# A change to a kernel

A Trainium2 kernel in raw Bass. Each change is traced through the code before it is run; then its result is given, and at the end why.

## The inputs

From the reference program:

~~~python
kernel_name = 'mk_seq_preln_d2_jaxref_r8_1499e8'
~~~

The reference program's inputs, by name, type and shape:

~~~text
L0_attn_hidden_states: float32 [4, 1024, 128]
L0_attn_wq: float32 [128, 128]
L0_attn_bq: float32 [128]
L0_attn_wk: float32 [128, 128]
L0_attn_bk: float32 [128]
L0_attn_wv: float32 [128, 128]
L0_attn_bv: float32 [128]
L0_attn_wo: float32 [128, 128]
L0_attn_bo: float32 [128]
L0_attn_wfq: float32 [128, 128]
L0_attn_bfq: float32 [128]
L0_attn_wfg: float32 [128, 128]
L0_attn_bfg: float32 [128]
L0_attn_up: float32 [16, 1, 8]
L0_attn_uz: float32 [16, 1, 8]
L0_ffn_gate_w: float32 [64, 128]
L0_ffn_gate_b: float32 [64]
L0_ffn_w1: float32 [64, 88, 128]
L0_ffn_w2: float32 [64, 128, 88]
L0_ffn_w3: float32 [64, 88, 128]
L0_ffn_ws1: float32 [176, 128]
L0_ffn_ws2: float32 [128, 176]
L0_ffn_ws3: float32 [176, 128]
L1_attn_ln1_g: float32 [128]
L1_attn_ln1_b: float32 [128]
L1_attn_wq: float32 [128, 128]
L1_attn_wk: float32 [128, 128]
L1_attn_wv: float32 [128, 128]
L1_attn_wo: float32 [128, 128]
L1_attn_bo: float32 [128]
L1_attn_ln2_g: float32 [128]
L1_attn_ln2_b: float32 [128]
L1_attn_w_ff1: float32 [128, 512]
L1_attn_b_ff1: float32 [512]
L1_attn_w_ff2: float32 [512, 128]
L1_attn_b_ff2: float32 [128]
L1_attn_w_d: float32 [128, 128]
L1_attn_b_d: float32 [128]
L1_ffn_router_w: float32 [8, 128]
L1_ffn_gate_w: float32 [8, 128, 256]
L1_ffn_gate_b: float32 [8, 256]
L1_ffn_up_w: float32 [8, 128, 256]
L1_ffn_up_b: float32 [8, 256]
L1_ffn_down_w: float32 [8, 256, 128]
L1_ffn_down_b: float32 [8, 128]
~~~

## The kernel

This version passes the check below. Parts that the changes do not touch are left out, as marked.

~~~python
from contextlib import ExitStack, contextmanager
import concourse.bass as bass
from concourse import mybir
F32 = mybir.dt.float32
F32R = mybir.dt.float32r
BF16 = mybir.dt.bfloat16
I32 = mybir.dt.int32
U32 = mybir.dt.uint32
ALU = mybir.AluOpType
ACT = mybir.ActivationFunctionType
X_AXIS = mybir.AxisListType.X
P = 128
D = 128
B, S = 4, 1024
# ... lines 15 to 18 left out
NG = H0 // GH
R = 32
EPS = 1e-5
START = 1
E1, F1 = 8, 256
LS = 1
TPS = (2 * B * S // LS - E1) // P + E1
SLOT = D + 2
# ... lines 27 to 30 left out
def stand_alone(eng):
    eng.nop(nofuse=True)
class Steps:
    def __init__(self, eng, sem, base=0, alone=False):
        self.eng, self.sem, self.base, self.alone, self.n = eng, sem, base, alone, 0
    def done(self, ins):
        ins.then_inc(self.sem, 1)
        self.n += 1
# ... lines 39 to 42 left out
    def do(self, ins):
        self.done(ins)
        self.settle()
def project_batches(nc, t, sem, ps):
    ctx = ExitStack()
    with ctx:
        def sb(name, shape, dt=F32):
            return ctx.enter_context(nc.sbuf_tensor(name, shape, dt))
# ... lines 51 to 59 left out
        half = sb("half", [P, TB])
        xn = sb("xn", [P, TB, D])
        xT = sb("xT", [P, S])
# ... lines 63 to 68 left out
        g2 = sb("g2", [P, TB, H0])
# ... lines 70 to 72 left out
        loaded, st_own, own, rst, trd, turned, xts, act, pe = (sem("p1_" + n) for n in (
            "loaded", "stat_steps", "dve_steps", "rstd_ready", "xn_ready", "xn_turned", "xn_copied",
            "act_steps", "pe_steps"))
        tok, evac = sem("p1_qkv_ready"), sem("p1_qkv_taken")
        halfs = sem("p1_half_ready")
        block = ctx.enter_context(nc.Block())
        @block.sync
        def _(sp):
            def rows(b, counter):
# ... lines 82 to 99 left out
        STAT_STEPS, DVE_STEPS = TB + 2, 9
# ... lines 101 to 180 left out
        def _(a):
            a.wait_ge(loaded, N_LOADED)
            def turned_rows(b):
                a.wait_ge(turned, b + 1)
                a.activation(xT[:], t["tp"][:], ACT.Copy).then_inc(xts, 1)
# ... lines 186 to 206 left out
        def _(e):
            e.wait_ge(loaded, N_LOADED)
            def turn(b):
                e.wait_ge(trd, b + 1)
                for i in range(TB):
                    last = e.transpose(t["tp"][:, i * P:(i + 1) * P], xn[:, i, :], t["ident"][:])
                last.then_inc(turned, 1)
# ... lines 214 to 281 left out
class Ring:
    BANKS = 3
    def __init__(self, events, after=None, b=None):
        self.events, self.after = sorted(events, key=lambda x: x[0]), after
# ... lines 286 to 297 left out
    def bank(self, n):
        return (self.at + n) % self.BANKS
    def full(self, n):
# ... lines 301 to 303 left out
    def before(self, n):
# ... lines 305 to 308 left out
def attend(nc, t, sem, ps):
    ctx = ExitStack()
    with ctx:
        def sb(name, shape, dt=F32):
            return ctx.enter_context(nc.sbuf_tensor(name, shape, dt))
# ... lines 314 to 337 left out
        block = ctx.enter_context(nc.Block())
# ... lines 339 to 392 left out
        def _(sp):
            for s in t["spent1"]:
                sp.sem_clear(s)
            rows = t["ybuf"].rearrange("(p n) d -> p (n d)", p=P)
# ... lines 397 to 403 left out
            W = zeros.shape[1]
# ... lines 405 to 420 left out
        def _(pool):
            def build(b, u):
                v = b * NG + u
                s = Steps(pool, pool_own, v * POOL_STEPS, alone=True)
                s.settle()
                pool.wait_ge(qk_copied, v * 4)
                stand_alone(pool)
                build_rows(pool, t, bass.ds(b * TB, TB), u, s)
            for u in range(1, NG):
                build(0, u)
            with pool.Fori(1, B) as b:
                for u in range(NG):
                    pool.wait_ge(pv_done, (b * NG + u - NG + 1) * STEPS)
                    build(b, u)
        @block.tensor
        def _(e):
            def event(b, ring, n):
# ... lines 438 to 440 left out
                bank = tp[ring.bank(n)]
# ... lines 442 to 445 left out
                else:
                    _, was, w, half = ring.events[m]
# ... lines 448 to 478 left out
            def score_step(b, n, first):
                g, hf, kt, pair = n // 32, n // 16 % 2, n // 2 % 8, n % 2
# ... lines 481 to 530 left out
        def _(a):
            def operands(b, ring, n):
                _, kind, u, c = ring.events[n]
                bank = tp[ring.bank(n)]
# ... lines 535 to 539 left out
                else:
                    dst = {"Q": qT, "K": kT}[kind][u % NG]
# ... lines 542 to 545 left out
            def body(b, first, last):
                ring = ring_of(b, first, last)
                turns = [n for n, x in enumerate(ring.events) if x[1] in "QKM"]
                for n in range(2 * BS):
                    k = n // 2
                    a.wait_ge(s_ready, b * 2 * BS + n + 1)
                    if n % 2 == 0 and (k >= 4 or not first):
                        a.wait_ge(pv_done, b * BS + k - 3)
                    a.activation(probs[:, n % SLOTS, :, :], scores[:, n % 2, :, :], ACT.Exp)\
                        .then_inc(p_ready, 1)
                    while turns and ring.events[turns[0]][0] < k + (1 if n % 2 else 0.5):
                        operands(b, ring, turns.pop(0))
                    if n % 2 == 0 and k % 8 == 1 and (k > 1 or not first):
                        context(b, k // 8 - 1)
                if last:
                    context(b, 2 * NG - 1)
# ... lines 562 to 566 left out
        def _(dve):
# ... lines 568 to 576 left out
            def event(b, ring, n):
                _, kind, u, at = ring.events[n]
                bank = tp[ring.bank(n)]
# ... lines 580 to 596 left out
            def body(b, first, last):
                ring = ring_of(b, first, last)
                for n in range(len(ring.events)):
                    event(b, ring, n)
# ... lines 601 to 605 left out
E0, K0, CAP, I0 = 64, 6, 64, 88
SI = 2 * I0
ROW = 2 * D
N_TOK = B * S
# ... lines 610 to 618 left out
        last = dve.tensor_scalar(out[:, k, :], src[:, tile, :], mv[:, 0, bass.ds(tile, 1)],
                                 mv[:, 1, bass.ds(tile, 1)], ALU.subtract, ALU.mult)
# ... lines 621 to 627 left out
    s.do(dve.scalar_tensor_tensor(out=tmp[:, 0, :], in0=tmp[:, 0, :], scalar=0.25, in1=tmp[:, 0, :],
                                  op0=ALU.mult, op1=ALU.mult))
    s.do(dve.tensor_tensor(mv[:, 1, :], tmp[:, 0, :], tmp[:, 1, :], ALU.add))
STATS_STEPS = 7
def output_projection(nc, t, sem, ps):
    ctx = ExitStack()
    with ctx:
        def sb(name, shape, dt=F32):
            return ctx.enter_context(nc.sbuf_tensor(name, shape, dt))
# ... lines 637 to 641 left out
        loaded, biased, taken, turned, turned_sb, proj, added, own, varr = (sem("p3_" + n) for n in (
            "loaded", "x_biased", "ctx_taken", "turned", "turned_copied", "projected", "added",
            "dve_steps", "var_ready"))
        block = ctx.enter_context(nc.Block())
        @block.sync
        def _(sp):
            for s in t["spent2"]:
                sp.sem_clear(s)
            for counter in (turned, added):
                sp.sem_inc(counter, START)
            sp.dma_start(wo[:], t["wo"]).then_inc(loaded, 16)
            sp.dma_start(bo[:], t["bo"].partition_broadcast(P)).then_inc(loaded, 16)
            load_weights(sp, t["w4"])
        @block.gpsimd
        def _(pool):
            pool.wait_ge(loaded, 32)
            with pool.Fori(0, NC) as c:
                pool.tensor_tensor(X[:, bass.ds(c * CH, CH), :], X[:, bass.ds(c * CH, CH), :],
                                   bo[:].unsqueeze(1).broadcast_to([P, CH, D]), ALU.add).then_inc(biased, 1)
            pool.wait_ge(own, STATS_STEPS)
            pool.tensor_tensor(mv[:, 1, :], mv[:, 1, :], t["neg_half"][:, 0:NT], ALU.pow).then_inc(varr, 1)
            pool.wait_ge(varr, 1)
        @block.scalar
        def _(a):
            def take(c, i):
                a.activation(ctile[:, i, :, :], att[:, bass.ds(c * CH, CH), :], ACT.Copy).then_inc(taken, 1)
            def body(c, i, first, last):
                if not last:
                    a.wait_ge(turned, START + c)
                    take(c + 1, 1 - i)
                a.wait_ge(turned, START + c + 1)
                a.activation(cT[:, i, :], ps[i][:], ACT.Copy).then_inc(turned_sb, 1)
            take(0, 0)
            chunks(a, body)
        @block.tensor
        def _(e):
            e.wait_ge(loaded, 32)
            def turn(c, i):
                e.wait_ge(taken, c + 1)
                for k in range(CH):
                    last = e.transpose(ps[i][:, k * P:(k + 1) * P], ctile[:, i, k, :], t["ident"][:])
                last.then_inc(turned, 1)
            def body(c, i, first, last_chunk):
                if not last_chunk:
                    turn(c + 1, 1 - i)
                e.wait_ge(turned_sb, c + 1)
                if not first:
                    e.wait_ge(added, START + c - 1)
                for k in range(CH):
                    last = e.matmul(ps[2 + i][:, k * D:(k + 1) * D], cT[:, i, k * P:(k + 1) * P], wo[:],
                                    start=True, stop=True)
                last.then_inc(proj, 1)
            turn(0, 0)
            chunks(e, body)
        @block.vector
        def _(dve):
# ... lines 698 to 700 left out
            def body(c, i, first, last):
                dve.wait_ge(proj, c + 1)
                dve.wait_ge(biased, c + 1)
                xc = X[:, bass.ds(c * CH, CH), :]
                dve.tensor_tensor(xc, xc, ps[2 + i][:].rearrange("p (k d) -> p k d", k=CH),
                                  ALU.add).then_inc(added, 1)
                if not first:
                    dve.wait_ge(added, START + c)
                    statistics(c - 1)
            chunks(dve, body)
            dve.wait_ge(added, START + NC)
# ... lines 712 to 714 left out
def load_weights(sp, w):
    for dst, src in w["transfers"]:
        sp.dma_start(dst, src).then_inc(w["loaded"], 16)
# ... lines 718 to 725 left out
def gate_and_shared(nc, t, sem, ps):
    ctx = ExitStack()
    with ctx:
        def sb(name, shape, dt=F32):
            return ctx.enter_context(nc.sbuf_tensor(name, shape, dt))
# ... lines 731 to 741 left out
        silu = sb("silu", [I0, 2 * CH * P])
        hid = sb("hid", [I0, 2, 2 * CH * P])
        X, mv, keys = t["X"], t["mv"], t["keys"]
        (pool_own, norm, turned, turned_sb, up, sil, hrd, down, gat, ex, own, kt, stored, ysum) = (
            sem("p4_" + n) for n in ("pool_steps", "x_normed", "turned", "turned_copied", "up_done", "silu_done",
                                     "hidden_ready", "down_done", "gate_done", "exp_done", "dve_steps",
                                     "keys_turned", "rows_stored", "z_added"))
        block = ctx.enter_context(nc.Block())
        rows = t["rows"].rearrange("(c k p) r -> c p k r", k=CH, p=P)
        DVE_STEPS, POOL_CHUNK = 6 + 3 * CH, 3
        FIRST = 1
        @block.sync
        def _(sp):
            for counter in (stored, hrd, ysum, kt, t["keys_in"]):
                sp.sem_inc(counter, START)
            with sp.Fori(0, NC // 2) as c2:
                for i in range(2):
                    c = 2 * c2 + i
                    sp.wait_ge(own, FIRST + (c + 1) * DVE_STEPS)
                    sp.dma_start(rows[c], xrow[:, i, :, :]).then_inc(stored, 16)
            sp.wait_ge(stored, START + 16 * NC)
        @block.gpsimd
        def _(pool):
# ... lines 765 to 767 left out
            def body(c, i, first, last):
                s = Steps(pool, pool_own, c * POOL_CHUNK, alone=True)
                score = xrow[:, i, :, D:D + E0]
                pool.wait_ge(own, FIRST + c * DVE_STEPS + 4)
                stand_alone(pool)
                s.do(pool.tensor_tensor(score, score, bc(den[:, i, :]), ALU.mult))
                s.do(pool.tensor_tensor(sel[:], score, gb[:].unsqueeze(1).broadcast_to([P, CH, E0]),
                                        ALU.add))
                pool.wait_ge(own, FIRST + c * DVE_STEPS + 6 + 2 * CH)
                stand_alone(pool)
                if not first:
                    pool.wait_ge(kt, START + c)
                    stand_alone(pool)
                s.do(pool.tensor_tensor(keyrow[:], mask[:], bc(tokv[:, bass.ds(c * CH, CH)]), ALU.mult))
                assert s.n == POOL_CHUNK
            chunks(pool, body)
        @block.scalar
        def _(a):
            def exponentials(c, i):
                a.wait_ge(own, FIRST + c * DVE_STEPS + 2)
                a.activation(xrow[:, i, :, D:D + E0], sc[:], ACT.Exp).then_inc(ex, 1)
            def body(c, i, first, last):
                a.wait_ge(up, c + 1)
                a.wait_ge(hrd, START + c)
                a.activation(silu[:], t["bank23"][0:I0, :], ACT.Silu).then_inc(sil, 1)
                if not last:
                    exponentials(c + 1, 1 - i)
            exponentials(0, 0)
            chunks(a, body)
        @block.tensor
        def _(e):
            e.wait_ge(loaded, LOADED)
            def turn(c, i):
                e.wait_ge(norm, c + 1)
                for k in range(CH):
                    last = e.transpose(ps[0][:, k * P:(k + 1) * P], xrow[:, i, k, 0:D], t["ident"][:])
                last.then_inc(turned, 1)
            def gate(c, i, first=False):
                e.wait_ge(turned_sb, c + 1)
                if not first:
                    e.wait_ge(own, FIRST + (c - 1) * DVE_STEPS + 2)
# ... lines 809 to 813 left out
            def turn_keys(c):
                e.wait_ge(pool_own, (c + 1) * POOL_CHUNK)
                e.wait_ge(t["keys_in"], START + c)
# ... lines 817 to 820 left out
            def down_rows(c, i):
                e.wait_ge(hrd, START + c + 1)
                e.wait_ge(ysum, START + c)
                for k in range(CH):
                    for f in range(2):
                        last = e.matmul(ps[6][:, k * D:(k + 1) * D],
                                        hid[:, i, f * CH * P + k * P:f * CH * P + (k + 1) * P],
                                        ws2[:, f, :], start=(f == 0), stop=(f == 1))
                last.then_inc(down, 1)
            def body(c, i, first, last_chunk):
                e.wait_ge(turned_sb, c + 1)
                e.wait_ge(hrd, START + c)
# ... lines 833 to 836 left out
                last.then_inc(up, 1)
# ... lines 838 to 851 left out
        def _(dve):
# ... lines 853 to 857 left out
            def turned_rows(c, i):
                dve.wait_ge(turned, c + 1)
                dve.tensor_copy(xnT[:, i, :], ps[0][:]).then_inc(turned_sb, 1)
# ... lines 861 to 888 left out
            def ranks(c, i):
                s = Steps(dve, own, FIRST + c * DVE_STEPS + 6 + 2 * CH, alone=True)
                s.settle()
                for k in range(CH):
                    s.done(dve.tensor_tensor_scan(xrow[:, i, k, D + E0:ROW], mask[:, k, :], zero[:],
                                                  0.0, ALU.add, ALU.add))
                assert 6 + 2 * CH + s.n == DVE_STEPS
            def hidden(c, i):
                dve.wait_ge(sil, c + 1)
                dve.tensor_tensor(hid[:, i, :], silu[:], t["bank45"][0:I0, :], ALU.mult).then_inc(hrd, 1)
            def finish(c):
                dve.wait_ge(kt, START + c + 1)
                dve.tensor_copy(keys[:, bass.ds(c * CH * P, CH * P)], ps[7][0:E0, :])\
                    .then_inc(t["keys_in"], 1)
                dve.wait_ge(down, c + 1)
                xc = X[:, bass.ds(c * CH, CH), :]
                dve.tensor_tensor(xc, xc, ps[6][:].rearrange("p (k d) -> p k d", k=CH),
                                  ALU.add).then_inc(ysum, 1)
            def body(c, i, first, last):
                sums(c, i)
                if not last:
                    if not first:
                        dve.wait_ge(stored, START + 16 * c)
                    normalise(c + 1, 1 - i)
                picks(c, i)
                if not last:
                    turned_rows(c + 1, 1 - i)
# ... lines 916 to 926 left out
            turned_rows(0, 0)
            logits(0, 0)
            chunks(dve, body)
            dve.wait_ge(t["keys_in"], START + NC)
def pick_slots(nc, t, sem, ps):
    ctx = ExitStack()
    with ctx:
        def sb(name, shape, dt=F32):
            return ctx.enter_context(nc.sbuf_tensor(name, shape, dt))
        half = N_TOK // 2
        fold = sb("fold", [P, half])
        work = sb("work", [P, half])
        first = sb("firstk", [P, CAP])
        both = sb("bothk", [E0, 2 * CAP])
        both2 = sb("bothk2", [E0, 2 * CAP])
        found = sb("found", [E0, CAP])
        keys, slotv = t["keys"], t["slotv"]
        own, turned = sem("p5_dve_steps"), sem("p5_turned")
# ... lines 945 to 950 stand in the diff
        @block.gpsimd
        def _(pool):
            t["w7"]["do_split"](pool)
        @block.vector
        def _(dve):
            s = Steps(dve, own)
            s.done(dve.tensor_copy(fold[0:E0, :], keys[:, 0:half]))
            s.do(dve.tensor_copy(fold[E0:P, :], keys[:, half:N_TOK]))
            def largest(out, a, b):
                for r in range(CAP // 8):
                    s.do(dve.max(out[:, r * 8:(r + 1) * 8], a[:]))
                    s.do(dve.match_replace(b[:], out[:, r * 8:(r + 1) * 8], a[:], 0.0))
                    a, b = b, a
            largest(first, fold, work)
            s.done(dve.tensor_copy(both[:, 0:CAP], first[0:E0, :]))
            s.do(dve.tensor_copy(both[:, CAP:2 * CAP], first[E0:P, :]))
            largest(found, both, both2)
            dve.wait_ge(turned, 1)
            v = ps[0][0:CAP, 0:E0].rearrange("p (j o) -> p j o", o=2)
            s.done(dve.tensor_copy(slotv[0:CAP, :], v[:, :, 0]))
            s.do(dve.tensor_copy(slotv[CAP:P, :], v[:, :, 1]))
            s.do(dve.tensor_scalar(t["tok"][:], slotv[:], -1.0, float(N_TOK), ALU.mult, ALU.add))
            s.do(dve.tensor_scalar(t["gidx"][:], t["tok"][:], float(N_TOK - 1), None, ALU.min))
            s.do(dve.tensor_scalar(t["full"][:], slotv[:], 0.0, None, ALU.is_gt))
            t["pick_steps"] = s.n
        @block.tensor
# ... lines 977 to 1158 stand in the diff
def expert_weights(nc, t, sb, sem):
    NF = F1 // P
    w = {}
    for n in ("high", "low"):
        w[n] = sb("gateup7" + n, [P, E1 * 2 * F1], F32R)
    w["down"] = sb("down7", [P, E1 * NF * D])
    w["loaded"], w["split_high"], w["split"] = (sem("w7_" + n) for n in ("loaded", "high_parts", "low_parts"))
    def load(sp):
        for i, n in enumerate(("gate_w1", "up_w1")):
            sp.dma_start(w["raw"][:, :, i, :], t[n].rearrange("e d f -> d e f")).then_inc(w["loaded"], 16)
        sp.dma_start(w["down"][:].rearrange("p (m d) -> p m d", d=D),
                     t["down_w1"].rearrange("e (n p) d -> p (e n) d", p=P)).then_inc(w["loaded"], 16)
    def split(pool):
        pool.wait_ge(w["loaded"], 48)
        raw = w["raw"][:].rearrange("p e w f -> p (e w f)")
        HALF = E1 * F1
        for i in range(2):
            h = slice(i * HALF, (i + 1) * HALF)
            pool.tensor_copy(w["high"][:, h], raw[:, h]).then_inc(w["split_high"], 1)
        pool.wait_ge(w["split_high"], 2)
        for i in range(2):
            h = slice(i * HALF, (i + 1) * HALF)
# ... lines 1181 to 1185 left out
def linear_weights(t, sb, sem):
    shapes = {"wk": [P, D], "wqv": [P, 2 * D], "wo": [P, D], "bo": [P, D], "block32": [P, D], "ln": [P, 2]}
    w = {n: sb("l1_" + n, shape) for n, shape in shapes.items()}
# ... lines 1189 to 1195 left out
def combine_and_attend(nc, t, sem, ps):
    ctx = ExitStack()
    with ctx:
        def sb(name, shape, dt=F32):
            return ctx.enter_context(nc.sbuf_tensor(name, shape, dt))
        CB = TB // CH
        assert CB == 2
        W, YB = CH * P, 4
# ... lines 1204 to 1206 left out
        yk = sb("yk", [P, YB, CH, K0 * D])
# ... lines 1208 to 1220 left out
        ld = [sem(f"p7_rows_loaded_{i}") for i in range(YB)]
        summed, xs, stat, own, rst, xo_r, h_r, biased = (sem("p7_" + n) for n in (
# ... lines 1223 to 1225 left out
        turned, kmm, qvm, q_turned, e_turned, ctx_done, applied, projected = (sem("p8_" + n) for n in (
# ... lines 1227 to 1231 left out
        block = ctx.enter_context(nc.Block())
# ... lines 1233 to 1239 left out
        def _(sp):
            for c in range(NC):
                if c >= YB:
                    sp.wait_ge(summed, c - YB + 1)
                sp.dma_start(yk[:, c % YB, :, :], y[c]).then_inc(ld[c % YB], 16)
        @block.gpsimd
        def _(pool):
            pool.wait_ge(ld8, LOADED)
            for i in range(NC + 4):
# ... lines 1249 to 1254 left out
                if there(i):
                    pool.wait_ge(own, (i + 1) * DEV_STEPS)
# ... lines 1257 to 1266 left out
        def _(e):
            e.wait_ge(ld8, LOADED)
            def sum_rows(c):
                e.wait_ge(ld[c % YB], 16 * (c // YB + 1))
# ... lines 1271 to 1276 left out
            def turn(c):
                e.wait_ge(h_r, c + 1)
                if c >= 2:
                    e.wait_ge(q_copied, c - 1)
                for k in range(CH):
                    last = e.transpose(ps[4][:, k * P:(k + 1) * P], h[:, c % 2, k, :], t["ident"][:])
                last.then_inc(turned, 1)
# ... lines 1284 to 1350 left out
        def _(a):
# ... lines 1352 to 1359 left out
            def copy_h(c):
                a.wait_ge(turned, c + 1)
                a.activation(hT[:, c % 2, :], ps[4][:], ACT.Identity, bias=lncol[:, 1:2],
                             scale=lncol[:, 0:1]).then_inc(h_copied, 1)
            def copy_k(c):
                a.wait_ge(kmm, c + 1)
                a.activation(kT[:, c // CB % 2, cols(c)], ps[1][:], ACT.Copy).then_inc(k_copied, 1)
# ... lines 1367 to 1374 left out
            def copy_q(c):
                a.wait_ge(q_turned, c + 1)
                a.activation(qT[:, c // CB % 2, cols(c)], ps[4][:], ACT.Copy).then_inc(q_copied, 1)
# ... lines 1378 to 1385 left out
            def copy_applied(b):
                a.wait_ge(applied, b + 1)
                a.activation(aT[:], t["bank67"], ACT.Copy).then_inc(a_copied, 1)
# ... lines 1389 to 1406 left out
        def _(dve):
            dve.wait_ge(ld8, LOADED)
            def add_rows(c):
                dve.wait_ge(summed, c + 1)
                xc = X[:, tiles(c), :]
                dve.tensor_tensor(xc, xc, ps[0][:].rearrange("p (k d) -> p k d", k=CH),
                                  ALU.add).then_inc(xs, 1)
# ... lines 1414 to 1465 left out
            def add(b):
                dve.wait_ge(projected, b + 1)
                dve.wait_ge(biased, (b + 1) * CB)
                for c in range(CB):
                    xc = XO[:, b * TB + c * CH:b * TB + (c + 1) * CH, :]
                    dve.tensor_tensor(xc, xc, ps[6 + c][:].rearrange("p (k d) -> p k d", k=CH),
                                      ALU.add).then_inc(added, 1)
# ... lines 1473 to 1519 left out
def feed_and_experts(nc, t, sem, ps):
    ctx = ExitStack()
    with ctx:
        def sb(name, shape, dt=F32):
            return ctx.enter_context(nc.sbuf_tensor(name, shape, dt))
        NF = FF // P
        W = 2 * F1
        RB, XB, YB = 4, 4, 4
        CPS, LIST = NC // LS, N_TOK // LS
        wf1, wf2, wd, lncol, bf1, bf2, bd, ld = (t["w9"][n] for n in ("wf1", "wf2", "wd", "ln", "bf1", "bf2",
                                                                      "bd", "loaded"))
        LOADED = 16 * len(t["w9"]["transfers"])
        rw, before, ones, slot0, tok2, tilenum, fills, biases, ld10 = (t["w10"][n] for n in (
# ... lines 1533 to 1542 left out
        rows = sb("slotrows", [P, RB, CH, SLOT])
# ... lines 1544 to 1559 left out
        xg = sb("xg7", [P, XB, SLOT])
        xh, xl = sb("xh7", [P, 2, P], F32R), sb("xl7", [P, 2, P], F32R)
        sil, hid, hidT = (sb(n, [P, 2, F1]) for n in ("sil7", "hid7", "hidT7"))
        yo, dest = sb("yo7", [P, YB, D]), sb("dest7", [P, 2 * YB], I32)
        nrm, turned, hts, f1, gl, xoturned, xots, d1, xs, stat, own, rst, xb_r = (
# ... lines 1565 to 1578 left out
        xturned, xhs, xls, up, sl, hd, hturned, hTs, dn, yo_r, dest_r = (sem("p11_" + n) for n in (
# ... lines 1580 to 1583 left out
        block = ctx.enter_context(nc.Block())
# ... lines 1585 to 1628 left out
        def _(pool):
# ... lines 1630 to 1643 left out
            def send(c, k):
# ... lines 1645 to 1647 left out
                for a in range(2):
                    pool.indirect_dma_start(
                        out=t["slots"],
                        out_offset=bass.IndirectOffsetOnAxis(ap=slot[:, c * CH + k, a:a + 1], axis=0),
                        in_=rows[:, c % RB, k, :], in_offset=None).then_inc(scat[c % RB], 16)
            def result_out(n):
# ... lines 1654 to 1656 left out
                pool.indirect_dma_start(
                    out=t["ypair"],
                    out_offset=bass.IndirectOffsetOnAxis(ap=dest[:, n % (2 * YB):n % (2 * YB) + 1], axis=0),
                    in_=yo[:, n % YB, :], in_offset=None, bounds_check=2 * N_TOK - 1,
                    oob_is_err=False).then_inc(yout[n % YB], 16)
# ... lines 1662 to 1678 left out
        def _(e):
            e.wait_ge(ld, LOADED)
            def turn(c):
                e.wait_ge(nrm, c + 1)
                if c:
                    e.wait_ge(hts, c)
                for k in range(CH):
                    last = e.transpose(ps[0][:, k * P:(k + 1) * P], h[:, c % 2, k, :], t["ident"][:])
                last.then_inc(turned, 1)
# ... lines 1688 to 1738 left out
            def product(c):
                bank = ps[5 + 2 * (c % 2)]
# ... lines 1741 to 1791 left out
            def gate_up(n):
# ... lines 1793 to 1797 left out
                bank = ps[2 + n % 2][:]
# ... lines 1799 to 1805 left out
                e.matmul(bank, xh[:, n % 2, :], w_low[:, at], start=False, stop=True).then_inc(up, 1)
# ... lines 1807 to 1814 left out
            def down(n):
# ... lines 1816 to 1819 left out
                bank = ps[6 + n % 2][:, 0:D]
# ... lines 1821 to 1843 left out
        def _(a):
            a.wait_ge(ld, LOADED)
            def turned_rows(c):
                a.wait_ge(turned, c + 1)
                if c >= 2:
                    a.wait_ge(f1, (c - 1) * NF)
                a.activation(hT[:, c % 2, :], ps[0][:], ACT.Identity, bias=lncol[:, 1:2],
                             scale=lncol[:, 0:1]).then_inc(hts, 1)
            def turned_sources(c):
# ... lines 1853 to 1855 left out
                a.activation(xoT[:, c % 2, :], ps[6][:], ACT.Copy).then_inc(xots, 1)
# ... lines 1857 to 1863 left out
            def router_rows(c):
# ... lines 1865 to 1867 left out
                a.activation(xfT[:], ps[6][:], ACT.Copy).then_inc(rts, 1)
# ... lines 1869 to 1871 left out
            a.activation(wf2T[:], ps[5][:], ACT.Copy).then_inc(w2ts, 1)
            for c in range(NC + 3):
# ... lines 1874 to 1877 left out
                if c == 0:
                    a.wait_ge(wfdm, 1)
                    a.activation(wfd[:], ps[5][:], ACT.Copy).then_inc(wfd_r, 1)
# ... lines 1881 to 1885 left out
            def high(n):
                a.wait_ge(xturned, n + 1)
                if n >= 2:
                    a.wait_ge(up, n - 1)
                a.activation(xh[:, n % 2, :], ps[n % 2][:, 0:P], ACT.Copy).then_inc(xhs, 1)
            def silu(n):
                a.wait_ge(up, n + 1)
                if n >= 2:
                    a.wait_ge(hd, n - 1)
                a.activation(sil[:, n % 2, :], ps[2 + n % 2][:, 0:F1], ACT.Silu).then_inc(sl, 1)
            def hidden_rows(n):
                a.wait_ge(hturned, n + 1)
                if n >= 2:
                    a.wait_ge(dn, n - 1)
                a.activation(hidT[:, n % 2, :], ps[4 + n % 2][:, 0:F1], ACT.Copy).then_inc(hTs, 1)
# ... lines 1901 to 1910 left out
        def _(dve):
            dve.wait_ge(ld, LOADED)
            dve.tensor_copy(bf2rep[:], bf2[:].broadcast_to([P, P])).then_inc(rep_r, 1)
            def normalise(c):
                if c >= 2:
                    dve.wait_ge(turned, c - 1)
# ... lines 1917 to 1921 left out
            def add_product(c):
# ... lines 1923 to 1925 left out
                dve.tensor_tensor(xc, xc, ps[5 + 2 * (c % 2)][:].rearrange("p (k d) -> p k d", k=CH),
                                  ALU.add).then_inc(xs, 1)
# ... lines 1928 to 1984 left out
            dve.tensor_tensor(cb[:], ps[7][:, 0:D], bd[:], ALU.add).then_inc(cb_r, 1)
# ... lines 1986 to 2043 left out
            def low(n):
                dve.wait_ge(xhs, n + 1)
                if n >= 2:
                    dve.wait_ge(up, n - 1)
                dve.tensor_tensor(xl[:, n % 2, :], ps[n % 2][:, 0:P], f32(xh[:, n % 2, :]), ALU.subtract)\
                    .then_inc(xls, 1)
                dve.wait_ge(xld[n % XB], 16 * (n // XB + 1))
                d, (l, j) = n % (2 * YB), divmod(n, TPS)
                dve.scalar_tensor_tensor(out=dest[:, d:d + 1], in0=xg[:, n % XB, D:D + 1],
                                         scalar=base[:, l, j:j + 1], in1=xg[:, n % XB, D + 1:D + 2],
                                         op0=ALU.is_le, op1=ALU.add).then_inc(dest_r, 1)
# ... lines 2055 to 2060 left out
            def result(n):
                dve.wait_ge(dn, n + 1)
                if n >= YB:
                    dve.wait_ge(yout[n % YB], 16 * (n // YB))
                dve.tensor_copy(yo[:, n % YB, :], ps[6 + n % 2][:, 0:D]).then_inc(yo_r, 1)
            def add_pairs(c):
                dve.wait_ge(yld[c % 4], 16 * (c // 4 + 1))
                for a, done in ((0, first_r), (1, both_r)):
                    for k in range(CH):
# ... lines 2070 to 2072 left out
                        dve.scalar_tensor_tensor(out=X[:, tile, :], in0=yk[:, c % 4, k, a * D:(a + 1) * D],
                                                 scalar=pw[:, a, tile:tile + 1], in1=X[:, tile, :],
                                                 op0=ALU.mult, op1=ALU.add).then_inc(done, 1)
# ... lines 2076 to 2088 left out
def network(nc, t):
    with ExitStack() as ctx:
        def sb(name, shape, dt=F32, c=ctx):
            return c.enter_context(nc.sbuf_tensor(name, shape, dt))
        def sem(name):
            return ctx.enter_context(nc.semaphore(name))
# ... lines 2095 to 2103 left out
        ps = [psum[:, i * 512:(i + 1) * 512] for i in range(8)]
# ... lines 2105 to 2108 left out
        ident = sb("ident", [P, P])
# ... lines 2110 to 2115 left out
        with nc.Block() as block:
            @block.sync
            def _(sp):
                sp.dma_start(ident[:], t["ident"]).then_inc(consts, 16)
                sp.wait_ge(consts, 16)
            @block.gpsimd
            def _(pool):
                pool.memset(t["neg_half"][:], -0.5)
        t["ident"] = ident
        t["w4"] = gate_weights(t, sb, sem)
        with ExitStack() as c:
            t["qkv"] = sb("qkv", [P, NT, 3 * D], F32, c)
            t["att"] = t["qkv"][:, :, 0:D]
            with ExitStack() as c2:
                t["gco"] = sb("gco", [P, NT, 2, H0], F32, c2)
                attention_buffers(t, lambda n, shape, dt=F32: sb(n, shape, dt, c2), sem)
                with passing() as (own_sem, t["spent1"]):
                    project_batches(nc, t, own_sem, ps)
                with passing() as (own_sem, t["spent2"]):
                    attend(nc, t, own_sem, ps)
            output_projection(nc, t, sem, ps)
        t["XO"] = sb("XO", [P, NT, D])
        t["w7"] = expert_weights(nc, t, sb, sem)
        t["w8"], t["w9"], t["w10"] = (weights(t, sb, sem) for weights in (
            linear_weights, feed_forward_weights, router_weights))
        with ExitStack() as c:
# ... lines 2142 to 2147 stand in the diff
                pick_slots(nc, t, sem, ps)
            routed_experts(nc, t, sem, ps)
        combine_and_attend(nc, t, sem, ps)
        feed_and_experts(nc, t, sem, ps)
def constants(np):
    u = np.arange(S, dtype=np.float64) - S // 2
    u2_low = np.mod(u * u, 128)
    one = np.ones(S)
    krows = np.stack([u * u - u2_low, u2_low, u * u - u2_low, u2_low, u, u, -one, -one], -1)
    part = np.arange(P)
    return {
        "ident": np.eye(P, dtype=np.float32),
        "kconst": np.ascontiguousarray(krows.reshape(TB, P, 8).transpose(1, 0, 2).astype(np.float32)),
        "hmask": (part[:, None] // DH0 == np.arange(H0)[None]).astype(np.float32),
        "block32": (part[:, None] // DH1 == part[None] // DH1).astype(np.float32),
        "before": np.triu(np.ones((P, P)), 1).astype(np.float32),
        "ones": np.ones((P, P), np.float32),
        "slot0": np.broadcast_to(np.tile(N_TOK // LS * np.arange(E1) + 1, CH), (P, CH * E1)).astype(np.float32),
        "tok2": (2 * (P * np.arange(NT)[None] + part[:, None])).astype(np.float32),
        "tilenum": np.broadcast_to(np.arange(TPS), (P, TPS)).astype(np.float32),
        "fills": np.broadcast_to(P * np.arange(NT), (P, NT)).astype(np.float32),
        "tokv": (N_TOK - P * np.arange(NT)[None] - part[:, None]).astype(np.float32),
    }
def kernel(**inputs):
# ... lines 2172 to 2179 left out
    for n in ("wq", "wk", "wv", "wo", "wfq", "wfg", "bq", "bk", "bv", "bo", "bfq", "bfg", "up", "uz"):
# ... lines 2181 to 2183 left out
    arrays["ws2T"] = f0["ws2"].T.reshape(2, I0, D).transpose(1, 0, 2)
    arrays["w1T"] = f0["w1"].transpose(2, 0, 1).reshape(D, E0 * I0)
    arrays["w3T"] = f0["w3"].transpose(2, 0, 1).reshape(D, E0 * I0)
    arrays["w2T"] = f0["w2"].transpose(2, 0, 1).reshape(I0, E0 * D)
# ... lines 2188 to 2193 left out
    for n in ("gate_w", "up_w", "down_w"):
# ... lines 2195 to 2200 left out
    t["rows"] = nc.dram_tensor("token_rows", (N_TOK, ROW), F32, kind="Internal").ap()
    t["ybuf"] = nc.dram_tensor("pick_rows", (N_TOK * K0, D), F32, kind="Internal").ap()
# ... lines 2203 to 2207 left out
~~~

## The check

Each version is built for the chip and then run in the instruction-level simulator with its race detector on. The run must end, and the outputs must be finite and agree with the reference within bounds. A version can fail by a data race, a semaphore race, a deadlock, NaN or inf, wrong values, a read of memory that it has not written, or a refusal by the build. The simulator fills memory that was never written with NaN and refuses most reads of bytes that still belong to an earlier tile.

## Change 1, to the kernel above

~~~diff
--- before.py
+++ after.py
@@ -945,6 +945,9 @@
         block = ctx.enter_context(nc.Block())
         @block.sync
         def _(sp):
+            for g in range(WB5):
+                t["w5"]["load_up"](sp, g)
+                t["w5"]["load_down"](sp, g)
             t["w7"]["load"](sp)
             for w in ("w8", "w9", "w10"):
                 load_weights(sp, t[w])
@@ -977,182 +980,171 @@
         def _(e):
             e.wait_ge(own, t["pick_steps"] - 5)
             e.transpose(ps[0][0:CAP, 0:E0], found[:], t["ident"][0:E0, 0:E0]).then_inc(turned, 1)
+GT5 = 4
+EG5 = 2 * GT5
+WB5 = 2
+def pick_weights(t, sb, sem):
+    w = {"up": sb("w1b", [P, WB5, 2, EG5 * I0]), "down": sb("w2b", [I0, WB5, EG5 * D])}
+    w["up_in"], w["down_in"] = ([sem(f"p6_{n}_weights_{i}") for i in range(WB5)] for n in ("up", "down"))
+    def load_up(sp, g):
+        for a, n in enumerate(("w1T", "w3T")):
+            sp.dma_start(w["up"][:, g % WB5, a, :], t[n][:, g * EG5 * I0:(g + 1) * EG5 * I0])\
+                .then_inc(w["up_in"][g % WB5], 16)
+    def load_down(sp, g):
+        sp.dma_start(w["down"][:, g % WB5, :], t["w2T"][:, g * EG5 * D:(g + 1) * EG5 * D])\
+            .then_inc(w["down_in"][g % WB5], 16)
+    w["load_up"], w["load_down"] = load_up, load_down
+    return w
 def routed_experts(nc, t, sem, ps):
     ctx = ExitStack()
     with ctx:
         def sb(name, shape, dt=F32):
             return ctx.enter_context(nc.sbuf_tensor(name, shape, dt))
-        GT = 4
-        NGR = E0 // 2 // GT
-        EG = 2 * GT
-        w1 = sb("w1b", [P, 2, EG * I0])
-        w3 = sb("w3b", [P, 2, EG * I0])
-        w2 = sb("w2b", [I0, 2, EG * D])
-        xg = [sb(f"xg{i}", [P, GT, ROW]) for i in range(2)]
-        sidx = [sb(f"sidx{i}", [P, GT], I32) for i in range(2)]
-        didx = [sb(f"didx{i}", [P, GT], I32) for i in range(2)]
-        yo = [sb(f"yo{i}", [P, GT, D]) for i in range(2)]
-        xT = sb("xgT", [P, GT * P])
-        silu = sb("silu5", [I0, GT * P])
-        hid = sb("hid5", [I0, 2, GT * P])
+        GT, EG = GT5, EG5
+        NGR = E0 // EG
+        XB, YB, AHEAD = 4, 4, 3
+        up_w, down_w, up_in, down_in = (t["w5"][n] for n in ("up", "down", "up_in", "down_in"))
+        xg = sb("xg5", [P, XB, GT, ROW])
+        yo = sb("yo5", [P, YB, GT, D])
+        xT = sb("xgT", [P, 2, GT * P])
+        silu, hid = sb("silu5", [I0, 2, GT * P]), sb("hid5", [I0, 2, GT * P])
         sr = sb("scorerank", [P, 2, GT, 2])
-        dst = sb("dstf", [P, NGR * GT])
-        w13, wd = ([sem(f"p6_{n}_weights_{i}") for i in range(2)] for n in ("up", "down"))
-        (ixr, dxr, gth, turned, turned_sb, up, sil, hrd, down, own, sct, freed, yrd) = (
-            sem("p6_" + n) for n in (
-                "index_ready", "target_ready", "gathered", "turned", "turned_copied", "up_done",
-                "silu_done", "hidden_ready", "down_done", "dve_steps", "scattered", "scatter_over",
-                "y_ready"))
+        dst, dsti = sb("dstf", [P, NGR * GT]), sb("dsti", [P, NGR * GT], I32)
+        gth = [sem(f"p6_rows_in_{i}") for i in range(XB)]
+        sct = [sem(f"p6_rows_out_{i}") for i in range(YB)]
+        turned, turned_sb, up, sil, hrd, down, own, yrd = (sem("p6_" + n) for n in (
+            "turned", "turned_copied", "up_done", "silu_done", "hidden_ready", "down_done", "dve_steps",
+            "y_ready"))
         block = ctx.enter_context(nc.Block())
         DVE_STEPS = EG + 4
         tok, full, gidx = t["tok"], t["full"], t["gidx"]
-        def groups(eng, body):
-            for g in range(2):
-                body(g, g, g, False, 0)
-            with eng.Fori(1, NGR // 2 - 1) as g2:
-                for i in range(2):
-                    body(2 * g2 + i, i, 2, False, g2)
-            body(NGR - 2, 0, 2, False, NGR // 2 - 1)
-            body(NGR - 1, 1, 2, True, NGR // 2 - 1)
+        came = lambda g: 16 * GT * (g // XB + 1)
         @block.sync
         def _(sp):
-            for counter in (up, down, yrd, hrd, freed):
-                sp.sem_inc(counter, START)
-            def body(g, i, before, last, pair):
-                if before >= 2:
-                    sp.wait_ge(up, START + g - 1)
-                sp.dma_start(w1[:, i, :], t["w1T"][:, bass.ds(g * EG * I0, EG * I0)]).then_inc(w13[i], 16)
-                sp.dma_start(w3[:, i, :], t["w3T"][:, bass.ds(g * EG * I0, EG * I0)]).then_inc(w13[i], 16)
-                if before >= 2:
-                    sp.wait_ge(down, START + g - 1)
-                sp.dma_start(w2[:, i, :], t["w2T"][:, bass.ds(g * EG * D, EG * D)]).then_inc(wd[i], 16)
-            groups(sp, body)
+            for g in range(WB5, NGR):
+                sp.wait_ge(up, g - WB5 + 1)
+                t["w5"]["load_up"](sp, g)
+                sp.wait_ge(down, g - WB5 + 1)
+                t["w5"]["load_down"](sp, g)
         @block.gpsimd
         def _(pool):
-            def gather(g, i, before):
-                if before:
-                    pool.wait_ge(gth, g * 16 * GT)
-                if before >= 2:
-                    pool.wait_ge(turned, g - 1)
-                    pool.wait_ge(own, (g - 1) * DVE_STEPS)
-                stand_alone(pool)
-                pool.tensor_copy(sidx[i][:], gidx[:, bass.ds(g * GT, GT)]).then_inc(ixr, 1)
-                pool.wait_ge(ixr, g + 1)
+            def gather(g):
+                if g >= XB:
+                    pool.wait_ge(turned, g - XB + 1)
+                    pool.wait_ge(own, (g - XB + 1) * DVE_STEPS)
+                    stand_alone(pool)
+                for k in range(GT):
+                    pool.indirect_dma_start(
+                        out=xg[:, g % XB, k, :], out_offset=None, in_=t["rows"],
+                        in_offset=bass.IndirectOffsetOnAxis(ap=gidx[:, g * GT + k:g * GT + k + 1], axis=0)
+                    ).then_inc(gth[g % XB], 16)
+            def scatter(g):
+                pool.wait_ge(own, (g + 1) * DVE_STEPS)
+                pool.wait_ge(yrd, g + 1)
                 stand_alone(pool)
                 for k in range(GT):
                     pool.indirect_dma_start(
-                        out=xg[i][:, k, :], out_offset=None, in_=t["rows"],
-                        in_offset=bass.IndirectOffsetOnAxis(ap=sidx[i][:, k:k + 1], axis=0)
-                    ).then_inc(gth, 16)
-            def scatter(g, i, before):
-                if before:
-                    pool.wait_ge(sct, g * 16 * GT)
-                pool.sem_inc(freed, 1)
-                pool.wait_ge(own, (g + 1) * DVE_STEPS)
-                stand_alone(pool)
-                pool.tensor_copy(didx[i][:], dst[:, bass.ds(g * GT, GT)]).then_inc(dxr, 1)
-                pool.wait_ge(dxr, g + 1)
-                pool.wait_ge(yrd, START + g + 1)
-                stand_alone(pool)
+                        out=t["ybuf"],
+                        out_offset=bass.IndirectOffsetOnAxis(ap=dsti[:, g * GT + k:g * GT + k + 1], axis=0),
+                        in_=yo[:, g % YB, k, :], in_offset=None, bounds_check=N_TOK * K0 - 1,
+                        oob_is_err=False).then_inc(sct[g % YB], 16)
+            for g in range(AHEAD):
+                gather(g)
+            for g in range(NGR):
+                scatter(g)
+                if g + AHEAD < NGR:
+                    gather(g + AHEAD)
+            for i in range(YB):
+                pool.wait_ge(sct[i], 16 * GT * (NGR // YB))
+        @block.tensor
+        def _(e):
+            def turn(g):
+                e.wait_ge(gth[g % XB], came(g))
+                if g >= 2:
+                    e.wait_ge(turned_sb, g - 1)
                 for k in range(GT):
-                    pool.indirect_dma_start(
-                        out=t["ybuf"], out_offset=bass.IndirectOffsetOnAxis(ap=didx[i][:, k:k + 1], axis=0),
-                        in_=yo[i][:, k, :], in_offset=None, bounds_check=N_TOK * K0 - 1,
-                        oob_is_err=False).then_inc(sct, 16)
-            def body(g, i, before, last, pair):
-                if not last:
-                    gather(g + 1, 1 - i, before + 1)
-                if before:
-                    scatter(g - 1, 1 - i, before - 1)
-                if last:
-                    scatter(g, i, before)
-            gather(0, 0, 0)
-            groups(pool, body)
-            pool.wait_ge(sct, 16 * GT * NGR)
+                    last = e.transpose(ps[g % 2][:, k * P:(k + 1) * P], xg[:, g % XB, k, 0:D], t["ident"][:])
+                last.then_inc(turned, 1)
+            def hidden_rows(g):
+                e.wait_ge(turned_sb, g + 1)
+                e.wait_ge(up_in[g % WB5], 32 * (g // WB5 + 1))
+                if g >= 2:
+                    e.wait_ge(hrd, g - 1)
+                for a in range(2):
+                    for x in range(EG):
+                        last = e.matmul(ps[2 + 2 * a + g % 2][0:I0, x * CAP:(x + 1) * CAP],
+                                        up_w[:, g % WB5, a, x * I0:(x + 1) * I0],
+                                        xT[:, g % 2, x * CAP:(x + 1) * CAP], start=True, stop=True)
+                last.then_inc(up, 1)
+            def down_rows(g):
+                e.wait_ge(down_in[g % WB5], 16 * (g // WB5 + 1))
+                e.wait_ge(hrd, g + 1)
+                if g >= 2:
+                    e.wait_ge(yrd, g - 1)
+                for x in range(EG):
+                    last = e.matmul(ps[6 + g % 2][(x % 2) * CAP:(x % 2 + 1) * CAP, (x // 2) * D:(x // 2 + 1) * D],
+                                    hid[:, g % 2, x * CAP:(x + 1) * CAP], down_w[:, g % WB5, x * D:(x + 1) * D],
+                                    start=True, stop=True)
+                last.then_inc(down, 1)
+            turn(0)
+            for g in range(NGR):
+                hidden_rows(g)
+                if g + 1 < NGR:
+                    turn(g + 1)
+                if g:
+                    down_rows(g - 1)
+            down_rows(NGR - 1)
         @block.scalar
         def _(a):
-            with a.Fori(0, NGR) as g:
-                a.wait_ge(up, START + g + 1)
-                a.activation(silu[:], ps[1][0:I0, :], ACT.Silu).then_inc(sil, 1)
-        @block.tensor
-        def _(e):
-            def turn(g, i):
-                e.wait_ge(gth, (g + 1) * 16 * GT)
-                for k in range(GT):
-                    last = e.transpose(ps[0][:, k * P:(k + 1) * P], xg[i][:, k, 0:D], t["ident"][:])
-                last.then_inc(turned, 1)
-            def down_rows(g, i, pair):
-                e.wait_ge(wd[i], (pair + 1) * 16)
-                e.wait_ge(hrd, START + g + 1)
-                e.wait_ge(yrd, START + g)
-                for x in range(EG):
-                    last = e.matmul(ps[3][(x % 2) * CAP:(x % 2 + 1) * CAP, (x // 2) * D:(x // 2 + 1) * D],
-                                    hid[:, i, x * CAP:(x + 1) * CAP], w2[:, i, x * D:(x + 1) * D],
-                                    start=True, stop=True)
-                last.then_inc(down, 1)
-            def body(g, i, before, last_group, pair):
-                e.wait_ge(turned_sb, g + 1)
-                e.wait_ge(w13[i], (pair + 1) * 32)
-                e.wait_ge(hrd, START + g)
-                for w, bank in ((w1, 1), (w3, 2)):
-                    for x in range(EG):
-                        last = e.matmul(ps[bank][0:I0, x * CAP:(x + 1) * CAP],
-                                        w[:, i, x * I0:(x + 1) * I0], xT[:, x * CAP:(x + 1) * CAP],
-                                        start=True, stop=True)
-                last.then_inc(up, 1)
-                if before:
-                    down_rows(g - 1, 1 - i, pair if i else pair - 1)
-                if last_group:
-                    down_rows(g, i, pair)
-                else:
-                    turn(g + 1, 1 - i)
-            turn(0, 0)
-            groups(e, body)
+            def turned_rows(g):
+                a.wait_ge(turned, g + 1)
+                a.activation(xT[:, g % 2, :], ps[g % 2][:], ACT.Copy).then_inc(turned_sb, 1)
+            turned_rows(0)
+            for g in range(NGR):
+                a.wait_ge(up, g + 1)
+                if g >= 2:
+                    a.wait_ge(hrd, g - 1)
+                a.activation(silu[:, g % 2, :], ps[2 + g % 2][0:I0, :], ACT.Silu).then_inc(sil, 1)
+                if g + 1 < NGR:
+                    turned_rows(g + 1)
         @block.vector
         def _(dve):
-            def addresses(g, i, before):
+            def addresses(g):
                 s = Steps(dve, own, g * DVE_STEPS)
-                dve.wait_ge(gth, (g + 1) * 16 * GT)
-                if before >= 2:
-                    dve.wait_ge(yrd, START + g - 1)
+                dve.wait_ge(gth[g % XB], came(g))
                 for k in range(GT):
-                    v = xg[i][:, k, D:ROW].rearrange("p (a e) -> p a e", a=2)
                     for o in range(2):
-                        h = slice(o * CAP, (o + 1) * CAP)
-                        s.done(dve.tensor_copy(sr[h, i, k, :], v[h, :, bass.ds(g * EG + 2 * k + o, 1)]
-                                               .squeeze(2)))
+                        half, e = slice(o * CAP, (o + 1) * CAP), g * EG + 2 * k + o
+                        v = xg[half, g % XB, k, D:ROW].rearrange("p (a e) -> p a e", a=2)
+                        s.done(dve.tensor_copy(sr[half, g % 2, k, :], v[:, :, e]))
                 s.settle()
-                s.do(dve.tensor_tensor(sr[:, i, :, 0], sr[:, i, :, 0], full[:, bass.ds(g * GT, GT)], ALU.mult))
-                d = dst[:, bass.ds(g * GT, GT)]
-                s.do(dve.scalar_tensor_tensor(out=d, in0=tok[:, bass.ds(g * GT, GT)],
-                                              scalar=float(K0), in1=sr[:, i, :, 1], op0=ALU.mult,
-                                              op1=ALU.add))
-                s.do(dve.scalar_tensor_tensor(out=d, in0=full[:, bass.ds(g * GT, GT)],
-                                              scalar=-8.0, in1=d, op0=ALU.mult, op1=ALU.add))
-                s.do(dve.tensor_scalar(d, d, 7.0, None, ALU.add))
+                gs = slice(g * GT, (g + 1) * GT)
+                s.do(dve.tensor_tensor(sr[:, g % 2, :, 0], sr[:, g % 2, :, 0], full[:, gs], ALU.mult))
+                s.do(dve.scalar_tensor_tensor(out=dst[:, gs], in0=tok[:, gs], scalar=float(K0),
+                                              in1=sr[:, g % 2, :, 1], op0=ALU.mult, op1=ALU.add))
+                s.do(dve.scalar_tensor_tensor(out=dst[:, gs], in0=full[:, gs], scalar=-8.0, in1=dst[:, gs],
+                                              op0=ALU.mult, op1=ALU.add))
+                s.do(dve.tensor_scalar(dsti[:, gs], dst[:, gs], 7.0, None, ALU.add))
                 assert s.n == DVE_STEPS
-            def turned_rows(g):
-                dve.wait_ge(turned, g + 1)
-                dve.tensor_copy(xT[:], ps[0][:]).then_inc(turned_sb, 1)
-            def results(g, i):
-                dve.wait_ge(freed, START + g)
-                dve.wait_ge(down, START + g + 1)
-                dve.tensor_tensor(yo[i][:], ps[3][:].rearrange("p (k d) -> p k d", k=GT),
-                                  sr[:, i, :, 0].unsqueeze(2).broadcast_to([P, GT, D]),
+            def results(g):
+                if g >= YB:
+                    dve.wait_ge(sct[g % YB], 16 * GT * (g // YB))
+                dve.wait_ge(down, g + 1)
+                dve.tensor_tensor(yo[:, g % YB, :, :], ps[6 + g % 2][:].rearrange("p (k d) -> p k d", k=GT),
+                                  sr[:, g % 2, :, 0].unsqueeze(2).broadcast_to([P, GT, D]),
                                   ALU.mult).then_inc(yrd, 1)
-            def body(g, i, before, last, pair):
+            addresses(0)
+            for g in range(NGR):
                 dve.wait_ge(sil, g + 1)
-                dve.tensor_tensor(hid[:, i, :], silu[:], ps[2][0:I0, :], ALU.mult).then_inc(hrd, 1)
-                if before:
-                    results(g - 1, 1 - i)
-                if last:
-                    results(g, i)
-                else:
-                    addresses(g + 1, 1 - i, before + 1)
-                    turned_rows(g + 1)
-            addresses(0, 0, 0)
-            turned_rows(0)
-            groups(dve, body)
+                if g >= 2:
+                    dve.wait_ge(down, g - 1)
+                dve.tensor_tensor(hid[:, g % 2, :], silu[:, g % 2, :], ps[4 + g % 2][0:I0, :], ALU.mult)\
+                    .then_inc(hrd, 1)
+                if g:
+                    results(g - 1)
+                if g + 1 < NGR:
+                    addresses(g + 1)
+            results(NGR - 1)
 H1, DH1 = 4, 32
 FF = 4 * D
 KSCALE = DH1 ** -0.25
@@ -2142,6 +2134,7 @@
             t["w7"]["raw"] = sb("gateup7", [P, E1, 2, F1], F32, c)
             for n, dt in (("slotv", F32), ("tok", F32), ("full", F32), ("gidx", I32)):
                 t[n] = sb(n, [P, E0 // 2], dt, c)
+            t["w5"] = pick_weights(t, lambda n, shape: sb(n, shape, F32, c), sem)
             with ExitStack() as c2:
                 t["keys"] = sb("keys", [E0, N_TOK], F32, c2)
                 gate_and_shared(nc, t, sem, ps)
~~~

### Trace

1. The diff in order.
 - `pick_slots`, sync: loads for g = 0, 1 into `w["up"]` and `w["down"]`, on semaphores `up_in` and `down_in`.
 - `pick_weights`: `up` [128, 2, 2, 704], `down` [88, 2, 1024], four semaphores.
 - `routed_experts` buffers: `xg5` and `yo5` with four slots; `xT`, `silu`, `hid`, `sr` with two; `dst` and an I32 `dsti`; lists `gth` and `sct`.
 - sync loads g = 2..7. Pool gathers run three ahead and scatters take offsets from `dsti`. PE uses banks 0/1, 2/3, 4/5 and 6/7. ACT takes over the xT copy. DVE loses its `yrd` wait in `addresses`.
 - `network`: `t["w5"]` is allocated before `keys`.

2. Space. `up` is 2·2·704·4 = 11264 bytes and `down` 8192, together 19456 per partition, now alive beside `keys` (16384). The routed phase has `xg5` 16384, `yo5` 8192, `xT`, `silu` and `hid` 4096 each, without `keys`. Visible large items in the gate phase are XO and X 32 KiB, w7 40 KiB, raw 16, keys 16, w5 19, and xrow, xnT, silu and hid about 24. That is about 147 KiB plus small weights, and the exact sum needs omitted lines. Nothing printed reaches about 208 KiB. `c2` opens after `w5`, so the nesting holds.

3. Are the weights loaded under the right name, and is each slot free? g = 0 and 1 go to slots 0 and 1 in `pick_slots`; no earlier printed block touches `w5`. PE waits `up_in[g % WB5], 32 * (g // WB5 + 1)`: 32 for g = 0, 64 for g = 2, 128 for g = 7. The g = 2 load starts after `up >= 1`, which hidden_rows(0) signals after its own wait for 32, so two loads never share an unfinished count. `down_in` gives 16, then 32 after `down >= 1`. Column slices end at 8·704 = 5632 and 8·1024 = 8192, the full widths. Closed by these waits.

4. Gathers. NGR = 8. Gathers 0, 1, 2 are issued, then scatter(0), gather(3), scatter(1), gather(4), up to gather(7) after scatter(4). gather(4) reuses slot 0 after `turned >= 1` and `own >= 12`: PE's transposes and DVE's rank reads of group 0 are done. Both readers had waited for `gth[0] >= 64`, so the second fill to 128 is cleanly separated. `gidx` columns reach 31 of 32 and were written in the earlier block. The offset form [P, 1] matches `dest` in the later phase. Closed.

5. Scatter. `dsti` is written by the twelfth DVE step, and Pool waits `own, (g + 1) * DVE_STEPS`; EG + 4 = 12 = 8 copies + 4 operations. The value is 6·tok + rank − 8·full + 7. With full = 1 it is 6·tok + rank − 1. With full = 0, tok = 4096 gives at least 24576 + 7, above `N_TOK * K0 - 1` = 24575, so it is dropped. `tensor_scalar` writing I32 is the form already used for `gidx`. Slot reuse in `yo`: results(4) waits `sct[0] >= 64`, results(7) waits `sct[3] >= 64`; final waits are 16·4·2 = 128. Do overlapping scatter groups conflict in `ybuf`? Each kept index belongs to one token and rank, and the four scatters in a group were already unordered before. Closed on distinct rows.

6. PE and ACT. turn(2) rewrites bank 0 after `turned_sb >= 1`, when ACT has copied group 0. hidden_rows(2) rewrites banks 2 and 4 after `hrd >= 1`; that DVE product waited `sil >= 1`, so ACT has left bank 2 as well. ACT's turned_rows(2) rewrites xT slot 0 inside trip 1, after `up >= 2`, and in-order PE completion covers hidden_rows(0). `silu` slot 0 for g = 2 waits `hrd >= 1`. For g = 7 each `g - 1` wait is 6, naming group 5, the last user of the slot. Bank collisions: the active writer and any reader are separated by parity or by these waits.

7. Down side. hid(g) waits `down >= g - 1`, so down_rows(g−2) has read the slot. down_rows(g) waits `yrd >= g - 1`, so bank 6 + g%2 has been read. The column tiles start at partitions 0 and 64 with one row placement, K = 88. Each matmul has start and stop set, so nothing accumulates across another's cleared bits. The DVE product has only one PSUM input. Closed.

8. Deadlock? down_rows(g) stands after turn(g+2), which needs gather(g+2), issued before scatter(g). So scatter(g)'s `yrd >= g+1` does not sit in front of what it needs. DVE's addresses(g+1) needs gather(g+1), issued after scatter(g−2), which needs results(g−2), executed one trip earlier. At the tail, down_rows(7), results(7) and scatter(7) follow one another. No cycle.

9. The removed wait. The old `addresses` had `if before >= 2: dve.wait_ge(yrd, START + g - 1)`, protecting `sr`. Now, in trip 1, results(0) reads `sr[:, 0, :, 0]`, then addresses(2) writes `sr[half, 0, k, :]` with only `gth[2] >= 64` between them. gather(2) is issued at the start, so that wait orders nothing. For g = 5, gather(5) follows scatter(2), which knows results(2), not results(3). So does the overwrite overtake the read? Both are VectorE instructions. The Trainium skill's VectorE page states that after each operation the next does not start until the pipe empties, and its PSUM page that VectorE's queue is strict FIFO. Its warning concerns read-after-write: a later read may see stale data. It also says an instruction that is not held starts earlier, so the drain is not a full fence. Here the direction is write-after-read: the reader is older and its elements enter the pipe first. The drain statement covers that direction in values. Whether the race detector demands a semaphore for it is not settled by a printed line, since the passing parts shown guard their scratch mostly through settles.

10. Read-after-write on DVE: results(g) reads `sr` after addresses(g) ended in `s.do`, which settles, and before that the eight copies are settled by `s.settle()`. `dst` in place is settled at each step. The xg view is 128 wide split 2 × 64, and e runs 0..63. Correct shapes.

11. Weighing. Counts, banks, slots and offsets all close. The riskiest access is the first copy of addresses(g) into `sr[g % 2]` after results(g−2) has read it. It rests on VectorE's in-order queue, with no semaphore behind it. If the detector treats same-engine write-after-read as unordered, a data race in `sr` would be the first failure. The order of the engine favours the version, so a pass is the more likely result, with that race as the main alternative.

Verdict before the run: it passes the check (chance of passing: 62 in 100).

### Result

The version failed with a data race.

~~~text
RaceCondition: Single-core race (core 0)
WRITE(scorerank) without proper synchronization with prior op READ(scorerank) which is DVE instruction #1631, but this WRITE is only synchronized with DVE instructions through #1629.
Prior Instruction I-13328 : DVE TensorTensor wait:S[p6_down_done]>=1 out=[dt.float32@yo5_set:[[2048, 128], [1, 512]]] in=[dt.float32@psum_set+3072:[[4096, 128], [1, 512]], dt.float32@scorerank_set:[[16, 128], [2, 4], [0, 128]]] op=AluOpType.mult  update:S[p6_y_ready]++1
Current Instruction I-13330 : DVE TensorCopy wait:S[p6_rows_in_2]>=64 out=[dt.float32@scorerank_set:[[16, 64], [1, 2]]] in=[dt.float32@xg5_set+2192:[[4096, 64], [64, 2]]]  update:S[p6_dve_steps]++1
~~~

## Trying a fix

Step 9 found this fault: READ #1631 is results(0) on `sr`, and I-13330 is the first copy of addresses(2), holding only `p6_rows_in_2` >= 64. The detector wants a semaphore even within DVE. The repair supplies the dropped wait, `yrd >= g - 1`, from g = 2.

~~~diff
--- before.py
+++ after.py
@@ -1113,4 +1113,6 @@
                 s = Steps(dve, own, g * DVE_STEPS)
                 dve.wait_ge(gth[g % XB], came(g))
+                if g >= 2:
+                    dve.wait_ge(yrd, g - 1)
                 for k in range(GT):
                     for o in range(2):
~~~

The increment that lifts `yrd` to g - 1 belongs to results(g - 2), the last reader of `sr[:, g % 2]`, so the copies now follow that read. It stands earlier in the same queue, so no deadlock arises, and no buffer or count changes. The remaining risk is a later fault the stop at group 2 hid, chiefly scatters of different groups now unordered in `ybuf`; their kept rows are distinct, so a pass is likely. Chance of passing: 86 in 100.

The patched version passed the check.

The pass confirms that the wait on `yrd` supplies the missing order; the patched version was not run on a chip. It cures the fault with the edge the old code had, and gives up only the freedom to start addresses(g) before results(g - 2) completes. The forecast calls scatters of different groups unordered, which does not hold for groups four or more apart: scatter(4) is ordered after scatter(0) through `dve.wait_ge(sct[g % YB], 16 * GT * (g // YB))` in results(4) and Pool's `pool.wait_ge(yrd, g + 1)`.

## Why change 1 failed

The deciding rule comes from the message: to the race detector, program order on VectorE does not count as synchronization for an overwrite. Before the change, `dve.wait_ge(yrd, START + g - 1)` under `before >= 2` protected these lines.

Harm on a chip is unclear: the Trainium skill's VectorE page measures stale same-engine reads after writes, and this is a write after a read.

The trace in hindsight. Step 9 found the exact pair and the missing wait, then left open whether the race detector needs a semaphore there. It also said that the drain covers this direction in values, just after noting that the drain is not a full fence; an argument about values does not meet the detector's question. Step 11 then took the in-order queue as enough: "The order of the engine favours the version".

The deleted lines pointed to the answer. In the old `addresses`, VectorE waited on a counter that, after the START offset, only its own `results` raised. `results` touches neither `xg` nor `dst`, so the wait could serve only the reuse of `sr`. Since the check includes a race detector, the missing edge had to be judged by semaphores, and the race belonged in the forecast rather than among the alternatives.

The patched version passed with that one wait restored, so the check found no second fault behind the first.

To carry over. When a rewrite drops an engine's wait on its own semaphore, find the buffer whose reuse it guarded; if no remaining wait or explicit drain orders the overwrite of a slot after its last read, expect the race detector to reject it, even on one in-order VectorE queue.
